# Expert phase: a small buffer for each tile's routing weight and target row, with the tile fetch ring released through it

A Trainium2 kernel in raw Bass, reviewed for correctness before it was run.

## The reference

~~~python
import numpy as np
import jax
import jax.numpy as jnp
def _softmax(x, axis=-1):
    return jax.nn.softmax(x, axis=axis)
def _gelu(x):
    return jax.nn.gelu(x, approximate=True)
def _silu(x):
    return jax.nn.silu(x)
def _sigmoid(x):
    return jax.nn.sigmoid(x)
def _layernorm(x, axis=-1, eps=1e-05):
    m = jnp.mean(x, axis=axis, keepdims=True)
    v = jnp.var(x, axis=axis, keepdims=True)
    return (x - m) / jnp.sqrt(v + eps)
def _scatter_add(tgt, idx, src, axis=0):
    return tgt.at[idx].add(src)
def _segment_sum(src, seg, n):
    return jax.ops.segment_sum(src, seg, n)
kernel_name = 'mk_decoder_postln_d1_seqx_r4_9f4146'
def setup_inputs(seed: int=0):
    np.random.seed(seed)
    _w = jnp.asarray
    def _rec_inputs():
        import jax
        import jax.numpy as jnp
        _rk = jax.random.key(seed)
        x = 7.22e-05 + 1 * jax.random.normal(jax.random.fold_in(_rk, 1), (8, 512, 256), jnp.float32)
        _lenS = 512 - jax.random.randint(jax.random.fold_in(_rk, 7), (8,), 0, max(1, 512 // 4) + 1, jnp.int32)
        _lenS2 = 512 - jax.random.randint(jax.random.fold_in(_rk, 8), (8,), 0, max(1, 512 // 4) + 1, jnp.int32)
        _ctx_1024P = jax.random.normal(jax.random.fold_in(_rk, 11), (8, 16, 256), jnp.float32)
        _ctx_1024c = jax.random.dirichlet(jax.random.fold_in(_rk, 511), 0.3 * jnp.ones((16,), jnp.float32), (8, 512))
        _ctx_1024t = jnp.einsum('bsk,bkd->bsd', _ctx_1024c, _ctx_1024P)
        _ctx_1024t = _ctx_1024t * jax.lax.rsqrt(jnp.mean(jnp.square(_ctx_1024t)) + 1e-12) * 0.953939
        ctx_1024 = 4.13588e-05 + 0.999923 * (_ctx_1024t + 0.3 * jax.random.normal(jax.random.fold_in(_rk, 611), (8, 512, 256), jnp.float32))
        fside_BxSxS2_0 = -1.47943e-05 + 1.00017 * jax.random.normal(jax.random.fold_in(_rk, 12), (8, 512, 512), jnp.float32)
        return (x, ctx_1024, fside_BxSxS2_0)
    x, ctx_1024, fside_BxSxS2_0 = _rec_inputs()
    def _L0_attn_setup():
        import jax, jax.numpy as jnp
        import numpy as np
        LN_EPS = 1e-05
        NUM_HEAD = 16
        key = jax.random.key(seed)
        ks = jax.random.split(key, 10)
        B, S, E = (2, 512, 256)
        sc = 0.02
        return {'x': jax.random.normal(ks[0], (B, S, E), jnp.float32), 'wq': jax.random.normal(ks[1], (E, E), jnp.float32) * sc, 'bq': jax.random.normal(ks[2], (E,), jnp.float32) * sc, 'wk': jax.random.normal(ks[3], (E, E), jnp.float32) * sc, 'bk': jax.random.normal(ks[4], (E,), jnp.float32) * sc, 'wv': jax.random.normal(ks[5], (E, E), jnp.float32) * sc, 'bv': jax.random.normal(ks[6], (E,), jnp.float32) * sc, 'wo': jax.random.normal(ks[7], (E, E), jnp.float32) * sc, 'bo': jax.random.normal(ks[8], (E,), jnp.float32) * sc, 'gamma': jnp.ones((E,), jnp.float32), 'beta': jnp.zeros((E,), jnp.float32)}
    _L0_attn_all = _L0_attn_setup()
    _L0_attn_in = {k: v for k, v in _L0_attn_all.items() if k in ('wq', 'bq', 'wk', 'bk', 'wv', 'bv', 'wo', 'bo', 'gamma', 'beta')}
    del _L0_attn_all
    def _L0_xattn_setup():
        import jax, jax.numpy as jnp
        import numpy as np
        D = 256
        key = jax.random.key(seed)
        ks = jax.random.split(key, 13)
        B, S, d = (4, 512, D)
        inp = {'q_in': jax.random.normal(ks[0], (B, S, d), jnp.float32), 'k_in': jax.random.normal(ks[1], (B, S, d), jnp.float32), 'v_in': jax.random.normal(ks[2], (B, S, d), jnp.float32), 'phi_risk': jax.random.normal(ks[3], (B, S, S), jnp.float32), 'phi_prio': jax.random.normal(ks[4], (B, S, S), jnp.float32), 'phi_impl': jax.random.normal(ks[5], (B, S, S), jnp.float32), 'Wq': jax.random.normal(ks[6], (d, d), jnp.float32) / np.sqrt(d), 'bq': jax.random.normal(ks[7], (d,), jnp.float32) * 0.01, 'Wk': jax.random.normal(ks[8], (d, d), jnp.float32) / np.sqrt(d), 'bk': jax.random.normal(ks[9], (d,), jnp.float32) * 0.01, 'Wv': jax.random.normal(ks[10], (d, d), jnp.float32) / np.sqrt(d), 'bv': jax.random.normal(ks[11], (d,), jnp.float32) * 0.01, 'beta_risk': jnp.float32(0.1), 'beta_prio': jnp.float32(0.1), 'beta_impl': jnp.float32(0.1)}
        return inp
    _L0_xattn_all = _L0_xattn_setup()
    _L0_xattn_in = {k: v for k, v in _L0_xattn_all.items() if k in ('Wq', 'bq', 'Wk', 'bk', 'Wv', 'bv', 'beta_risk', 'beta_prio', 'beta_impl')}
    del _L0_xattn_all
    def _L0_ffn_setup():
        import jax, jax.numpy as jnp
        import numpy as np
        TOP_K = 2
        key = jax.random.key(seed)
        ks = jax.random.split(key, 6)
        B, T, H, E, F = (2, 512, 256, 8, 1024)
        s = 0.02
        return {'hidden_states': jax.random.normal(ks[0], (B, T, H), dtype=jnp.float32), 'router_w': jax.random.normal(ks[1], (E, H), dtype=jnp.float32) * s, 'w1': jax.random.normal(ks[2], (E, F, H), dtype=jnp.float32) * s, 'b1': jax.random.normal(ks[3], (E, F), dtype=jnp.float32) * s, 'w2': jax.random.normal(ks[4], (E, H, F), dtype=jnp.float32) * s, 'b2': jax.random.normal(ks[5], (E, H), dtype=jnp.float32) * s}
    _L0_ffn_all = _L0_ffn_setup()
    _L0_ffn_in = {k: v for k, v in _L0_ffn_all.items() if k in ('router_w', 'w1', 'b1', 'w2', 'b2')}
    del _L0_ffn_all
    return {'x': x, 'ctx_1024': ctx_1024, 'fside_BxSxS2_0': fside_BxSxS2_0, 'L0_attn_wq': _L0_attn_in['wq'], 'L0_attn_bq': _L0_attn_in['bq'], 'L0_attn_wk': _L0_attn_in['wk'], 'L0_attn_bk': _L0_attn_in['bk'], 'L0_attn_wv': _L0_attn_in['wv'], 'L0_attn_bv': _L0_attn_in['bv'], 'L0_attn_wo': _L0_attn_in['wo'], 'L0_attn_bo': _L0_attn_in['bo'], 'L0_attn_gamma': _L0_attn_in['gamma'], 'L0_attn_beta': _L0_attn_in['beta'], 'L0_xattn_Wq': _L0_xattn_in['Wq'], 'L0_xattn_bq': _L0_xattn_in['bq'], 'L0_xattn_Wk': _L0_xattn_in['Wk'], 'L0_xattn_bk': _L0_xattn_in['bk'], 'L0_xattn_Wv': _L0_xattn_in['Wv'], 'L0_xattn_bv': _L0_xattn_in['bv'], 'L0_xattn_beta_risk': _L0_xattn_in['beta_risk'], 'L0_xattn_beta_prio': _L0_xattn_in['beta_prio'], 'L0_xattn_beta_impl': _L0_xattn_in['beta_impl'], 'L0_ffn_router_w': _L0_ffn_in['router_w'], 'L0_ffn_w1': _L0_ffn_in['w1'], 'L0_ffn_b1': _L0_ffn_in['b1'], 'L0_ffn_w2': _L0_ffn_in['w2'], 'L0_ffn_b2': _L0_ffn_in['b2']}
def reference(x, ctx_1024, fside_BxSxS2_0, L0_attn_wq, L0_attn_bq, L0_attn_wk, L0_attn_bk, L0_attn_wv, L0_attn_bv, L0_attn_wo, L0_attn_bo, L0_attn_gamma, L0_attn_beta, L0_xattn_Wq, L0_xattn_bq, L0_xattn_Wk, L0_xattn_bk, L0_xattn_Wv, L0_xattn_bv, L0_xattn_beta_risk, L0_xattn_beta_prio, L0_xattn_beta_impl, L0_ffn_router_w, L0_ffn_w1, L0_ffn_b1, L0_ffn_w2, L0_ffn_b2):
    import jax
    import jax.numpy as jnp
    def _L0_attn_ref(x, wq, bq, wk, bk, wv, bv, wo, bo, gamma, beta):
        import jax, jax.numpy as jnp
        import numpy as np
        LN_EPS = 1e-05
        NUM_HEAD = 16
        B, S, E = x.shape
        H = NUM_HEAD
        D = E // H
        Q = x @ wq + bq
        K = x @ wk + bk
        V = x @ wv + bv
        Q = Q.reshape(B * H, S, D)
        K = K.reshape(B * H, S, D)
        V = V.reshape(B * H, S, D)
        scores = jnp.einsum('bqd,bkd->bqk', Q, K) / jnp.sqrt(jnp.float32(D))
        attn = jax.nn.softmax(scores, axis=-1)
        ctx = jnp.einsum('bqk,bkd->bqd', attn, V)
        ctx = ctx.reshape(B, S, E)
        out = ctx @ wo + bo
        out = out + x
        mu = jnp.mean(out, axis=-1, keepdims=True)
        var = jnp.var(out, axis=-1, keepdims=True)
        out = (out - mu) * jax.lax.rsqrt(var + LN_EPS) * gamma + beta
        return out
    def _L0_xattn_ref(q_in, k_in, v_in, phi_risk, phi_prio, phi_impl, Wq, bq, Wk, bk, Wv, bv, beta_risk, beta_prio, beta_impl):
        import jax, jax.numpy as jnp
        import numpy as np
        D = 256
        d = q_in.shape[-1]
        scale = jnp.asarray(d, q_in.dtype) ** (-0.5)
        Q = q_in @ Wq.T + bq
        K = k_in @ Wk.T + bk
        V = v_in @ Wv.T + bv
        att = jnp.einsum('bsd,btd->bst', Q, K) * scale
        att = att + beta_risk * phi_risk + beta_prio * phi_prio - beta_impl * phi_impl
        w = jax.nn.softmax(att, axis=-1)
        return jnp.einsum('bst,btd->bsd', w, V)
    def _L0_ffn_ref(hidden_states, router_w, w1, b1, w2, b2):
        import jax, jax.numpy as jnp
        import numpy as np
        TOP_K = 2
        x = hidden_states
        router_logits = jnp.einsum('bth,eh->bte', x, router_w)
        topk_values, topk_indices = jax.lax.top_k(router_logits, TOP_K)
        topk_weights = jax.nn.softmax(topk_values.astype(jnp.float32), axis=-1).astype(x.dtype)
        h1 = jnp.einsum('bth,efh->btef', x, w1) + b1
        h1 = jax.nn.gelu(h1, approximate=False)
        expert_outputs = jnp.einsum('btef,ehf->bteh', h1, w2) + b2
        gather_idx = topk_indices[..., None]
        topk_expert_outputs = jnp.take_along_axis(expert_outputs, gather_idx, axis=2)
        mixed_output = jnp.sum(topk_expert_outputs * topk_weights[..., None], axis=2)
        return mixed_output
    x = _layernorm(x + _L0_attn_ref(x, L0_attn_wq, L0_attn_bq, L0_attn_wk, L0_attn_bk, L0_attn_wv, L0_attn_bv, L0_attn_wo, L0_attn_bo, L0_attn_gamma, L0_attn_beta), axis=-1)
    x = _layernorm(x + _L0_xattn_ref(x, ctx_1024, ctx_1024, fside_BxSxS2_0, fside_BxSxS2_0, fside_BxSxS2_0, L0_xattn_Wq, L0_xattn_bq, L0_xattn_Wk, L0_xattn_bk, L0_xattn_Wv, L0_xattn_bv, L0_xattn_beta_risk, L0_xattn_beta_prio, L0_xattn_beta_impl), axis=-1)
    x = _layernorm(x + _L0_ffn_ref(x, L0_ffn_router_w, L0_ffn_w1, L0_ffn_b1, L0_ffn_w2, L0_ffn_b2), axis=-1)
    return x
_drawn_inputs = setup_inputs
def setup_inputs(seed=0):
    import zlib
    import numpy as np
    out = dict(_drawn_inputs(seed))
    spreads = {'L0_attn_gamma': (1.0, 0.2), 'L0_attn_beta': (0.0, 0.1)}
    factors = {'fside_BxSxS2_0': 7.779,
     'L0_attn_wq': 8.0,
     'L0_attn_bq': 8.0,
     'L0_attn_wk': 8.0,
     'L0_attn_bk': 8.0,
     'L0_attn_wv': 8.0,
     'L0_attn_bv': 8.0,
     'L0_attn_wo': 8.0,
     'L0_attn_bo': 18.269,
     'L0_xattn_bq': 27.168,
     'L0_xattn_bk': 64.0,
     'L0_xattn_bv': 5.149,
     'L0_ffn_b1': 8.0,
     'L0_ffn_b2': 3.862}
    for name, (base, spread) in spreads.items():
        noise = np.random.default_rng([zlib.crc32(name.encode()), seed]).standard_normal(out[name].shape)
        drawn = base * np.exp(spread * noise) if base else spread * noise
        out[name] = jnp.asarray(drawn.astype(out[name].dtype))
    for name, factor in factors.items():
        out[name] = (out[name] * factor).astype(out[name].dtype)
    return out
~~~

## The kernel before

This version passed the check below.

Parts that the change does not touch are left out, as marked.

~~~python
from contextlib import ExitStack
import concourse.bass as bass
from concourse import mybir
F32 = mybir.dt.float32
BF16 = mybir.dt.bfloat16
FP16 = mybir.dt.float16
I32 = mybir.dt.int32
U32 = mybir.dt.uint32
ALU = mybir.AluOpType
ACT = mybir.ActivationFunctionType
AX = mybir.AxisListType
P = 128
E = 256
ET = E // P
HEADS = 4
HT = 32
G = 16
D = 16
S = 512
NJ = S // P
B = 8
T = B * S
UNITS = T // P
QB = S // P
TERMS = 6
KROWS = TERMS * D
VW = 50
NE = 8
FF = 1024
FC = FF // P
REGION = T + P
XW = E + 2
TILES = (2 * T + NE * (P - 1)) // P
DUMP = T
LAST = 4
GROUPS = UNITS // LAST
EPS = 1e-5
# ... lines 38 to 47 left out
def at(count):
    if not isinstance(count, Count):
        return count
    return count.add if isinstance(count.base, int) else count.base * count.mul + count.add
class Unit:
    def __init__(self, base, off, total=UNITS):
        self.base, self.off, self.total = base, off, total
        self.r = off % 4
        self.n = Count(base, 4, off)
        self.b = Count(base, 1, off // 4)
    def plus(self, k):
        return Unit(self.base, self.off + k, self.total)
    def fixed(self):
        return isinstance(self.base, int)
    def real(self):
        return not self.fixed() or 0 <= self.off < self.total
    def among_first(self, k):
        return self.fixed() and self.off < k
    def first(self):
        return self.fixed() and self.off == 0
def build_decoder(nc, a, out):
    ctx = ExitStack()
    with ctx:
        def sb(name, shape, dt):
            return ctx.enter_context(nc.sbuf_tensor("b_" + name, shape, dt))
        def ps(name, shape, dt):
            return ctx.enter_context(nc.psum_tensor("p_" + name, shape, dt))
        def sem(name):
            return ctx.enter_context(nc.semaphore("s_" + name))
        sorted_x = nc.dram_tensor("sorted_x", (NE * REGION + P, XW), F32).ap()
        sums = nc.dram_tensor("sums", (T + P, E), F32).ap()
# ... lines 79 to 145 left out
        x1t = sb("x1t", [P, ET, P], F32)
        qxt = sb("qxt", [P, ET, P], F32)
        kx = sb("kx", [P, 2 * ET * S], F32)
        vx = sb("vx", [P, 2 * QB * E], F32)
        nmx5 = sb("nmx5", [P, 2], F32)
        sum5 = sb("sum5", [P, 2], F32)
        y2 = sb("y2", [P, E], F32)
        pl = sb("pl", [P, 2, 2, XW], F32)
        x2t = sb("x2t", [P, ET, P], F32)
        lg = sb("lg", [P, NE], F32)
        top = sb("top", [P, 8], F32)
        topi = sb("topi", [P, 8], U32)
        topf = sb("topf", [P, 2], F32)
        oh = sb("oh", [P, 2, NE], F32)
        chosen = sb("chosen", [P, NE], BF16)
        gate = sb("gate", [P, 3], F32)
        base = sb("base", [P, NE], F32)
        ohb = sb("ohb", [P, 2, NE], F32)
        slotf = sb("slotf", [P, 2], F32)
        slot = sb("slot", [P, 2, 2], U32)
        cnt = sb("cnt", [P, NE], F32)
        w1 = arena1
        b1 = sb("b1", [P, NE * FC], F32)
        b2 = phi[:, :, :].rearrange("p u s -> p (u s)")
        pad = sb("pad", [P, XW], F32)
        iotap = sb("iotap", [P, 2], F32)
        starts = sb("starts", [P, NE], F32)
        padf = sb("padf", [P, NE], F32)
        padto = sb("padto", [P, NE], U32)
        cnt_i = sb("cnt_i", [1, 2, NE], I32)
        plan = sb("plan", [1, 4, NE], F32)
        tiles = sb("tiles", [1, TILES], F32)
        past = kx[0:1, 0:TILES * NE].rearrange("p (t e) -> p t e", e=NE)
        jump = kx[0:1, TILES * NE:2 * TILES * NE].rearrange("p (t e) -> p t e", e=NE)
        tabf = sb("tabf", [1, 3, TILES], F32)
        table = sb("table", [1, 2, TILES], I32)
        xg = sb("xg", [P, 4, XW], F32)
        w1f = arenaf[:, :].rearrange("p (a f) -> p a f", a=2)
        xgt = x1t, x2t
        hidden = [kx[:, 0:FC * P], kx[:, FC * P:2 * FC * P]]
        bw = sb("bw", [P, E], F32)
        yo = vx[:, 0:2 * E].rearrange("p (a e) -> p a e", a=2)
        tot = arena1[:, 0:UNITS * E].rearrange("p (u e) -> p u e", e=E)
        fout = arena1[:, UNITS * E:2 * UNITS * E].rearrange("p (u e) -> p u e", e=E)
        fst = sb("fst", [P, 2, LAST, 6], F32)
        fmv = sb("fmv", [P, 2, LAST, 2], F32)
        fve = sb("fve", [P, 2, LAST], F32)
        frs = sb("frs", [P, 2, LAST], F32)
        fnb = sb("fnb", [P, 2, LAST], F32)
        pm = ps("pm", [P, 2, S], F32)
        pe_ = ps("pe", [P, 2, S], F32)
        pv = ps("pv", [P, 2, S], F32)
        pz = ps("pz", [P, 2, S], F32)
        def zb(bank):
            return pz[:, bank, :].bitcast(BF16)
        VEND = 2 * NJ * VW
        mrow_t = pv[:, 0, VEND:VEND + P // 2].bitcast(BF16)
        scores8 = pv[:, 1, VEND:VEND + NE]
        prefix = pv[:, 1, VEND + NE:VEND + 2 * NE]
        totals = pv[:, 1, VEND + 2 * NE:VEND + 3 * NE]
        s_wf = sem("first_weights_loaded")
        s_w = sem("weights_loaded")
        s_k = sem("constants_made")
        s_c2 = sem("coef_made")
        s_xt = [sem(f"xt_loaded{g}") for g in range(4)]
        s_xp = [sem(f"x_phi_loaded{g}") for g in range(4)]
        s_pqk = sem("proj_qk_done")
        s_pvv = sem("proj_v_done")
        s_q32 = sem("q32_written")
        s_h = sem("high_parts")
        s_r = sem("first_rest")
        s_m = sem("middle_parts")
        s_xv = sem("value_parts")
        s_rep = sem("parts_replicated")
        s_tr = sem("stack_transposed")
# ... lines 221 to 245 left out
        s_x1te = sem("x1t_written")
        s_qt = sem("qx_done")
        s_qte = sem("qx_written")
        s_kt = sem("kx_done")
        s_kte = sem("kx_written")
        s_vt = sem("vx_done")
        s_vte = sem("vx_written")
        s_ph = sem("phi_scaled")
        s_s = sem("cross_scores")
        s_t = sem("cross_max")
        s_e5 = sem("cross_exp")
        s_pt = sem("cross_p_transposed")
        s_pte = sem("cross_pt_written")
        s_pv5 = sem("cross_values")
        s_l5 = sem("ln5_steps")
        s_rs5 = sem("rstd5")
        s_x2 = sem("x2_written")
        s_pl2 = sem("x2_second_copy")
        s_x2d = [sem(f"x2_stored{g}") for g in range(2)]
        s_x2t = sem("x2_transposed")
        s_x2te = sem("x2t_written")
        s_rt = sem("router_done")
        s_rc = sem("choice_steps")
        s_e2 = sem("gate_exp")
        s_pf = sem("prefix_done")
        s_rd = sem("slot_steps")
        s_sc = [sem(f"rows_scattered{g}") for g in range(2)]
        s_w1 = sem("w1_loaded")
        s_w2 = sem("w2_loaded")
        s_b = sem("expert_biases_loaded")
        s_pad = sem("pad_steps")
        s_padd = sem("pads_written")
        s_plan = sem("plan_steps")
        s_tab = sem("table_written")
        s_fx = [sem(f"tile_loaded{g}") for g in range(4)]
        s_ft = sem("tile_transposed")
        s_fxt = sem("tile_t_written")
        s_fw = sem("w1_fetched")
        s_fh = sem("hidden_banks")
        s_fg = sem("gelu_banks")
        s_fy = sem("expert_out")
        s_fb = sem("bias_weighted")
        s_fo = sem("result_written")
        s_fs = sem("results_scattered")
        s_rl = [sem(f"sums_loaded{g}") for g in range(GROUPS)]
        s_ln = sem("last_ln_steps")
        s_nb = sem("last_bias")
        s_lr = sem("last_rstd")
        s_ly = sem("first_half_normalised")
        s_la = sem("second_half_normalised")
        s_out = sem("output_stored")
        block = ctx.enter_context(nc.Block())
        first_loads = [(wqkv[:], a["wqkv"]), (bqkv[:], a["bqkv"].partition_broadcast(P))]
        loads = [
            (wo[:], a["wo"]), (wqx[:], a["wqx"]), (wkx[:], a["wkx"]), (wvx[:], a["wvx"]),
            (rw[:], a["rw"]), (bo[:], a["bo"].partition_broadcast(P)),
            (gamma[:], a["gamma"].partition_broadcast(P)), (beta[:], a["beta"].partition_broadcast(P)),
            (bvx[:], a["bvx"].partition_broadcast(P)), (bqx[:], a["bqx"]), (bkx[:], a["bkx"]),
            (betas[:, 0:1], a["beta_risk"].partition_broadcast(P)),
            (betas[:, 1:2], a["beta_prio"].partition_broadcast(P)),
            (betas[:, 2:3], a["beta_impl"].partition_broadcast(P)),
        ]
        NLOADS = 16 * len(loads)
        NCONST = 16
        STACKS = [8, 11, 12, 13]
        LEADS = dict(front=3, peak=2, row=1, soft=0, attn=-1, cross=-2, route=-3)
        def stages(i):
            return {name: Unit(i.base[name] if i.looped else 0, i.off + lead) for name, lead in LEADS.items()}
        def shared(u):
            return u.fixed() and UNITS - 2 <= u.off < UNITS
        class Iteration:
            def __init__(self, base, off):
                self.base, self.off, self.looped = base, off, base is not None
        def own(eng, b, most=6):
            copy = eng.alloc_register(f"stage_base{nc.next_id()}")
            eng.reg_mov(copy, b)
            return eng.snap(copy, min_val=1, max_val=most)
        def run(eng, iteration):
# ... lines 324 to 329 left out
            for n in range(28, 35):
                iteration(stages(Iteration(None, n)), n == 28)
        def run_tiles(eng, iteration):
            for n in range(-1, 4):
                iteration(Unit(0, n, TILES))
            with eng.Fori(1, (TILES - 2) // 4) as b:
                base = own(eng, b, (TILES - 2) // 4 - 1)
                for r in range(4):
                    iteration(Unit(base, r, TILES))
            for n in range(4 * ((TILES - 2) // 4), TILES + 1):
                iteration(Unit(0, n, TILES))
        @block.sync
        def _(sp):
            def load_t(u):
                if not u.real():
                    return
                if not (u.among_first(4)):
                    sp.wait_ge(s_vt, at(u.n - 3))
                sp.dma_start(xt[:, u.r], a["xt"][bass.ds(at(u.n), 1)].rearrange("o p e t -> p (o e) t")).then_inc(s_xt[u.r], 16)
                sp.dma_start(ct[:, u.r], a["ct"][bass.ds(at(u.n), 1)].rearrange("o p e t -> p (o e) t")).then_inc(s_xt[u.r], 16)
            with nc.allow_non_contiguous_dma(reason="bias columns"):
                for dst, src in first_loads:
                    sp.dma_start(dst, src).then_inc(s_wf, 16)
                load_t(Unit(0, 0))
                for dst, src in loads:
                    sp.dma_start(dst, src).then_inc(s_w, 16)
            def iteration(st_, _):
                load_t(st_["front"].plus(1))
                i = st_["soft"]
                if i.real():
                    if not (i.among_first(4)):
                        sp.wait_ge(s_ph, at(i.n - 3))
                    sp.dma_start(xin[:, i.r], a["x"][bass.ds(at(i.n), 1)].rearrange("o t e -> (o t) e")).then_inc(s_xp[i.r], 16)
                    sp.dma_start(phi[:, i.r], a["phi"][bass.ds(at(i.n), 1)].rearrange("o t e -> (o t) e")).then_inc(s_xp[i.r], 16)
                u = st_["route"]
                if u.real():
                    sp.wait_ge(s_x2, at(u.n + 1))
                    sp.dma_start(sums[bass.ds(at(u.n) * P, P), :], pl[:, u.r % 2, 0, 0:E]).then_inc(s_x2d[u.r % 2], 16)
                u = st_["row"]
                if u.real():
# ... lines 370 to 374 left out
                if u.real():
                    sp.wait_ge(s_xv, at(u.n + 1))
                    sp.nop(nofuse=True)
                    if not (u.among_first(4)):
                        sp.wait_ge(s_pv, at(4 * u.n - 12))
                    for hh in range(HEADS):
# ... lines 381 to 390 left out
                iteration(st_, entry)
                soft = st_["soft"]
                if not soft.fixed():
                    return
                if soft.off == UNITS - 3:
                    sp.wait_ge(s_vt, UNITS)
                    sp.wait_ge(s_tr, 4 * UNITS)
                    for g in range(4):
                        sp.wait_ge(s_vs[g], 256 * UNITS // 4)
                    load_w1(0, 1, 2, 3)
                if soft.off == UNITS - 2:
                    sp.wait_ge(s_mxq, 16 * UNITS)
                    sp.wait_ge(s_qkt, 16 * (UNITS - 2))
                    load_w1(4)
                    load_w2(6)
                if soft.off == UNITS - 1:
                    sp.wait_ge(s_pv, 4 * UNITS - 3)
                    load_w2(0)
                    sp.wait_ge(s_pv, 4 * UNITS - 2)
                    load_w2(1, 4)
                    sp.wait_ge(s_qkt, 16 * UNITS)
                    load_w1(5)
                    load_w2(7)
                if soft.off == UNITS:
                    sp.wait_ge(s_pv, 4 * UNITS - 1)
                    load_w2(2)
                    sp.wait_ge(s_pv, 4 * UNITS)
                    load_w1(6)
                    load_w2(3, 5)
            load_w1(7)
            sp.dma_start(b1[:].rearrange("p (e c) -> p e c", e=NE), a["b1"]).then_inc(s_b, 16)
            run(sp, with_weights)
            sp.wait_ge(s_ph, UNITS)
            sp.dma_start(b2[:], a["b2"].partition_broadcast(P)).then_inc(s_b, 16)
            def fetch(t):
                if not t.real():
                    return
                if not t.among_first(4):
                    sp.wait_ge(s_fs, at(16 * t.n - 48))
                row = sp.value_load(table[0:1, 0, bass.ds(at(t.n), 1)], min_val=0, max_val=NE * REGION)
                expert = sp.value_load(table[0:1, 1, bass.ds(at(t.n), 1)], min_val=0, max_val=NE - 1)
                sp.wait_ge(s_padd, expert * 16 + 48)
                sp.dma_start(xg[:, t.r, :], sorted_x[bass.ds(row, P), :]).then_inc(s_fx[t.r], 16)
            sp.wait_ge(s_tab, 1)
            for g in range(2):
                sp.wait_ge(s_sc[g], 32 * UNITS // 2)
            fetch(Unit(0, 0, TILES))
            run_tiles(sp, lambda t: fetch(t.plus(2)))
            sp.wait_ge(s_fs, 16 * TILES)
            for g in range(GROUPS):
                sp.dma_start(tot[:, g * LAST:(g + 1) * LAST, :], sums[g * LAST * P:(g + 1) * LAST * P, :].rearrange("(u t) e -> t u e", t=P)).then_inc(s_rl[g], 16)
            for g in range(GROUPS):
                sp.wait_ge(s_ly, g + 1)
                sp.wait_ge(s_la, g + 1)
                sp.dma_start(out[g * LAST:(g + 1) * LAST].rearrange("u t e -> t u e"), fout[:, g * LAST:(g + 1) * LAST, :]).then_inc(s_out, 16)
            sp.wait_ge(s_out, 16 * GROUPS)
        @block.gpsimd
        def _(pool):
            for t, v in ((identf, 0.0), (identb, 0.0), (before, 1.0), (onesb, 1.0), (half, -0.5)):
                pool.memset(t[:], v).then_inc(s_k, 1)
            pool.memset(xv[:, :, 3 * D:3 * D + 1], 1.0).then_inc(s_k, 1)
            pool.memset(xv[:, :, 3 * D + 1:VW], 0.0).then_inc(s_k, 1)
            pool.memset(pad[:], 0.0).then_inc(s_k, 1)
            pool.iota(starts[:], [[REGION, NE]], base=0, channel_multiplier=0, allow_small_or_imprecise_dtypes=True)
            pool.iota(iotap[:], [[DUMP, 2]], base=0, channel_multiplier=1, allow_small_or_imprecise_dtypes=True)
            pool.iota(tiles[:], [[1, TILES]], base=0, channel_multiplier=0, allow_small_or_imprecise_dtypes=True)
            pool.iota(iota8[:], [[1, NE]], base=0, channel_multiplier=0, allow_small_or_imprecise_dtypes=True)
            pool.iota(cnt[:], [[REGION, NE]], base=0, channel_multiplier=0, allow_small_or_imprecise_dtypes=True)
            pool.iota(ids[:], [[0, 2]], base=0, channel_multiplier=1, allow_small_or_imprecise_dtypes=True).then_inc(s_k, 1)
            pool.wait_ge(s_k, NCONST - 3)
            for t in (identf, identb):
                pool.affine_select(out=t[:], in_=t[:], compare_op=ALU.not_equal, fill=1.0, base=0,
                                   pattern=[[-1, P]], channel_multiplier=1).then_inc(s_k, 1)
            pool.affine_select(out=before[:], in_=before[:], compare_op=ALU.is_ge, fill=0.0, base=-1,
                               pattern=[[1, P]], channel_multiplier=-1).then_inc(s_k, 1)
            pool.wait_ge(s_w, NLOADS)
            pool.wait_ge(s_k, NCONST)
            def rstd(which, ready, count, done):
                pool.wait_ge(ready, at(count))
                pool.tensor_tensor(rs[:, which:which + 1], ve[:, which:which + 1], half[:], ALU.pow).then_inc(done, 1)
            def iteration(st_, _):
                soft, attn, route = st_["soft"], st_["attn"], st_["route"]
                if route.real():
                    rstd(2, s_l5, 5 * route.n + 5, s_rs5)
                for k in range(16):
# ... lines 476 to 481 left out
                        c0 = (hh * NJ + j) * S
                        pool.wait_ge(s_exp, at(16 * soft.n + k + 1))
                        pool.tensor_tensor(low[:, c0:c0 + S], prob[:, c0:c0 + S], prob_hi[:, 2 * c0 + 1:2 * c0 + 2 * S:2],
                                           ALU.subtract).then_inc(s_lo, 1)
                    if k == 4 and attn.real():
                        pool.wait_ge(s_xp[attn.r], at(32 * attn.b + 32))
                        if not attn.first():
                            pool.wait_ge(s_x1, at(attn.n))
                        pool.tensor_tensor(xb[:, 0, :], xin[:, attn.r, :], bo[:], ALU.add).then_inc(s_xb, 1)
                        pool.tensor_tensor(xb[:, 1, :], xin[:, attn.r, :], beta[:], ALU.add).then_inc(s_xb, 1)
                    if k == 13 and route.real():
                        pool.wait_ge(s_rd, at(7 * route.n + 7))
                        pool.wait_ge(s_pl2, at(route.n + 1))
                        g = route.r % 2
                        pool.nop(nofuse=True)
                        for c in range(2):
                            pool.indirect_dma_start(sorted_x, bass.IndirectOffsetOnAxis(ap=slot[:, g, c:c + 1], axis=0),
                                                    pl[:, g, c, :], None, bounds_check=NE * REGION + P - 1).then_inc(s_sc[g], 16)
            pool.wait_ge(s_pad, 1)
            pool.dma_start(sorted_x[NE * REGION:NE * REGION + P, :], pad[:]).then_inc(s_padd, 16)
            pool.dma_start(sums[DUMP:DUMP + P, :], pad[:, 0:E]).then_inc(s_padd, 16)
            run(pool, iteration)
            pool.wait_ge(s_pad, 3)
            for e in range(NE):
                pool.wait_ge(s_padd, 16 * (e + 2))
                pool.indirect_dma_start(sorted_x, bass.IndirectOffsetOnAxis(ap=padto[:, e:e + 1], axis=0),
                                        pad[:], None, bounds_check=NE * REGION + P - 1).then_inc(s_padd, 16)
            pool.wait_ge(s_padd, 16 * (NE + 2))
            for g in range(2):
                pool.wait_ge(s_x2d[g], 16 * UNITS // 2)
            def scatter(t):
                t = t.plus(-1)
                if t.real():
                    pool.wait_ge(s_fo, at(t.n + 1))
                    if not t.first():
                        pool.wait_ge(s_fs, at(16 * t.n))
                    pool.nop(nofuse=True)
                    pool.indirect_dma_start(sums, bass.IndirectOffsetOnAxis(ap=xg[:, t.r, E + 1:E + 2].bitcast(U32), axis=0),
                                            yo[:, t.r % 2, :], None, bounds_check=T + P - 1, compute_op=ALU.add).then_inc(s_fs, 16)
            run_tiles(pool, scatter)
            for g in range(GROUPS):
                pool.wait_ge(s_ln, 3 * g + 3)
                pool.tensor_tensor(frs[:, g % 2, :], fve[:, g % 2, :], half[:].to_broadcast([P, LAST]), ALU.pow).then_inc(s_lr, 1)
        @block.tensor
        def _(pe):
            pe.wait_ge(s_wf, 32)
            pe.wait_ge(s_k, NCONST)
            read = {}
            def wait_low(u, chunks):
                if shared(u):
                    pe.wait_ge(s_lo, 16 * (UNITS - 2) + 8 * (u.off - UNITS + 2) + chunks // 2)
                    pe.wait_ge(s_lod, 8 * (u.off - UNITS + 2) + chunks // 2)
                else:
                    pe.wait_ge(s_lo, at(16 * u.n + chunks))
            def bank(z, reader, count):
                if z in read:
                    pe.wait_ge(read[z][0], at(read[z][1]))
                read[z] = (reader, count)
            def side(k, st_):
                front, peak, row, attn = st_["front"], st_["peak"], st_["row"], st_["attn"]
                cross, route = st_["cross"], st_["route"]
                if k == 0 and front.real():
                    pe.wait_ge(s_xt[front.r], at(32 * front.b + 32))
                    bank(0, s_q32, 2 * front.n + 1)
                    for e in range(ET):
                        last = nc.tensor.matmul(pz[:, 0, :], xt[:, front.r, e, :], wqkv[:, e, 0:2 * E], start=e == 0, stop=e == ET - 1)
                    last.then_inc(s_pqk, 1)
                if k == 1 and front.real():
                    bank(1, s_q32, 2 * front.n + 2)
                    for e in range(ET):
                        last = nc.tensor.matmul(pz[:, 1, 0:E], xt[:, front.r, e, :], wqkv[:, e, 2 * E:3 * E], start=e == 0, stop=e == ET - 1)
                    last.then_inc(s_pvv, 1)
                if k == 2 and cross.real():
                    pe.wait_ge(s_x1, at(cross.n + 1))
                    bank(0, s_x1te, cross.n + 1)
# ... lines 557 to 585 left out
                if k == 6 and cross.real():
# ... lines 587 to 589 left out
                    for e in range(ET):
                        last = nc.tensor.matmul(pz[:, 0, :], qxt[:, e, :], kx[:, bass.ds(par * (ET * S) + e * S, S)], start=e == 0, stop=e == ET - 1)
                    last.then_inc(s_s, 1)
                if k == 7 and attn.real():
# ... lines 594 to 632 left out
                if k == 14 and cross.real():
# ... lines 634 to 637 left out
                    for j in range(QB):
                        last = nc.tensor.matmul(pz[:, 0, 0:E], p5t[:, j, :], vx[:, bass.ds(par * (QB * E) + j * E, E)], start=j == 0, stop=j == QB - 1)
                    last.then_inc(s_pv5, 1)
                if k == 15 and peak.real():
# ... lines 642 to 645 left out
            def iteration(st_, entry):
                peak, soft = st_["peak"], st_["soft"]
                if entry:
                    read[0] = (s_l5, 5 * st_["cross"].plus(-1).n + 2)
                    read[1] = (s_vte, st_["peak"].plus(-1).n + 1)
                for k in range(16):
                    hh, j = divmod(k, NJ)
# ... lines 653 to 692 left out
            def tile(t):
                n = t.plus(1)
                if n.real():
                    pe.wait_ge(s_fx[n.r], at(16 * n.b + 16))
                    if not n.among_first(2):
                        pe.wait_ge(s_fxt, at(n.n - 1))
                    for e in range(ET):
                        last = nc.tensor.transpose(pz[:, n.r % 2, e * P:e * P + P], xg[:, n.r, e * P:e * P + P], identf[:])
                    last.then_inc(s_ft, 1)
                if t.real():
# ... lines 703 to 706 left out
                    for c in range(FC):
                        if c % 4 == 0 and not t.among_first(2):
                            pe.wait_ge(s_fg, at(2 * t.n - 3 + c // 4))
                        for e in range(ET):
# ... lines 711 to 713 left out
                        if c % 4 == 3:
                            last.then_inc(s_fh, 1)
                o = t.plus(-1)
                if o.real():
                    expert = pe.value_load(table[0:1, 1, bass.ds(at(o.n), 1)], min_val=0, max_val=NE - 1)
                    if not o.among_first(2):
                        pe.wait_ge(s_fo, at(o.n - 1))
                    for c in range(FC):
                        if c % 4 == 0:
                            pe.wait_ge(s_fg, at(2 * o.n + 1 + c // 4))
                        last = nc.tensor.matmul(pv[:, o.r % 2, 0:E], hidden[o.r % 2][:, c * P:c * P + P],
                                                arena2[:, bass.ds(expert * (FC * E) + c * E, E)], start=c == 0, stop=c == FC - 1)
                    last.then_inc(s_fy, 1)
            run_tiles(pe, tile)
        @block.scalar
        def _(act):
# ... lines 730 to 736 left out
            def side(k, st_):
                front, peak, row, attn = st_["front"], st_["peak"], st_["row"], st_["attn"]
                cross, route = st_["cross"], st_["route"]
                if k == 5 and row.real():
                    act.wait_ge(s_mt, at(row.n + 1))
                    if not row.first():
                        act.wait_ge(s_mr[row.plus(-1).r], at(48 * row.plus(-1).b + 48))
                    act.activation(mrow[0:48, :], mrow_t[0:48, :], ACT.Copy).then_inc(s_mrow, 1)
                if k == 3 and route.real():
                    act.wait_ge(s_x2, at(route.n + 1))
                    act.activation(pl[:, route.r % 2, 1, 0:E], pl[:, route.r % 2, 0, 0:E], ACT.Copy).then_inc(s_pl2, 1)
                if k == 3 and front.real():
                    act.wait_ge(s_q32, at(2 * front.n + 2))
                    if not front.first():
                        before_ = front.plus(-1)
                        act.wait_ge(s_tr, at(4 * front.n))
                        act.wait_ge(s_vs[before_.r], at(256 * before_.b + 256))
# ... lines 754 to 778 left out
                if k == 6 and peak.real():
                    if peak.first():
                        act.wait_ge(s_w, NLOADS)
                    act.wait_ge(s_kt, at(peak.n + 1))
                    if not peak.among_first(8) and peak.r == 0:
                        act.wait_ge(s_s, at(4 * peak.b - 4))
                    par = at(peak.b) % 2
                    for m in range(ET):
                        last = act.activation(kx[:, bass.ds(par * (ET * S) + m * S + peak.r * P, P)], pz[:, 1, m * P:m * P + P],
                                              ACT.Identity, bias=bkx[:, m:m + 1])
                    last.then_inc(s_kte, 1)
# ... lines 790 to 834 left out
            def tile(t):
                if not t.real():
                    return
                expert = act.value_load(table[0:1, 1, bass.ds(at(t.n), 1)], min_val=0, max_val=NE - 1)
                if not t.among_first(2):
                    act.wait_ge(s_fy, at(t.n - 1))
                for c in range(FC):
                    if c % 4 == 0:
                        act.wait_ge(s_fh, at(2 * t.n + 1 + c // 4))
                    last = act.activation(hidden[t.r % 2][:, c * P:c * P + P], (pm, pe_)[t.r % 2][:, c // 4, (c % 4) * P:(c % 4) * P + P],
                                          ACT.Gelu, bias=b1[:, bass.ds(expert * FC + c, 1)])
                    if c % 4 == 3:
                        last.then_inc(s_fg, 1)
            run_tiles(act, tile)
            for g in range(GROUPS):
                act.wait_ge(s_nb, g + 1)
# ... lines 851 to 855 left out
        def _(dve):
            for g in range(4):
                dve.memset(ks[g][KROWS:KROWS + 3, :], 1.0).then_inc(s_k, 1)
            dve.wait_ge(s_k, NCONST)
            dve.tensor_copy(pad[:, E + 1:E + 2].bitcast(I32), iotap[:, 1:2]).then_inc(s_pad, 1)
            dve.wait_ge(s_wf, 32)
            def groups(t):
# ... lines 863 to 881 left out
            def prompt(k, st_):
# ... lines 883 to 889 left out
                if k == 0 and row.real():
                    dve.wait_ge(s_vt, at(row.n + 1))
                    par = at(row.b) % 2
                    dve.tensor_tensor(vx[:, bass.ds(par * (QB * E) + row.r * E, E)], pz[:, 1, 0:E], bvx[:], ALU.add).then_inc(s_vte, 1)
                if k == 0 and cross.real():
                    dve.wait_ge(s_rs2, at(cross.n + 1))
                    if not cross.among_first(2):
                        dve.wait_ge(s_x1t, at(cross.n - 1))
                    dve.tensor_scalar(x1[:, cross.r % 2, :], z1[:], mv[:, 1, 0:1], rs[:, 1:2], ALU.subtract, ALU.mult).then_inc(s_x1, 1)
# ... lines 899 to 904 left out
                if k == 2 and route.real():
                    g = route.r % 2
                    dve.wait_ge(s_rs5, at(route.n + 1))
                    if not (route.among_first(2)):
                        old = route.plus(-2)
                        uses = 2 * old.b + old.r // 2
                        dve.wait_ge(s_x2d[g], at(16 * uses + 16))
# ... lines 912 to 940 left out
            def side(k, st_):
# ... lines 942 to 990 left out
                if k == 12 and route.real():
# ... lines 992 to 1006 left out
                    dve.tensor_tensor(pl[:, g, 1, E:E + 1], gate[:, 1:2], pl[:, g, 0, E:E + 1], ALU.mult).then_inc(s_rd, 1)
                    dve.tensor_copy(pl[:, g, :, E + 1].bitcast(I32), ids[:]).then_inc(s_rd, 1)
                    dve.tensor_scalar(ids[:], ids[:], float(P), None, ALU.add)
                if k == 13 and attn.real():
# ... lines 1011 to 1050 left out
            step(4)
            dve.tensor_scalar(plan[:, 3, :], plan[:, 1, :], -float(P), float(REGION), ALU.mult, ALU.add).then_inc(s_plan, 1)
            dve.tensor_copy(plan[:, 2, 0:1], plan[:, 1, 0:1]).then_inc(s_plan, 1)
            for e in range(1, NE):
                step(5 + e)
                dve.tensor_tensor(plan[:, 2, e:e + 1], plan[:, 2, e - 1:e], plan[:, 1, e:e + 1], ALU.add).then_inc(s_plan, 1)
            n0 = 5 + NE
            step(n0)
            tb = tiles[:].unsqueeze(2).to_broadcast([1, TILES, NE])
            dve.tensor_tensor(past[:], tb, plan[:, 2:3, :].to_broadcast([1, TILES, NE]), ALU.is_ge).then_inc(s_plan, 1)
            step(n0 + 1)
            dve.tensor_tensor(jump[:], past[:], plan[:, 3:4, :].to_broadcast([1, TILES, NE]), ALU.mult).then_inc(s_plan, 1)
            dve.tensor_reduce(tabf[:, 0, :], past[:], AX.X, ALU.add).then_inc(s_plan, 1)
            step(n0 + 2)
            dve.tensor_reduce(tabf[:, 1, :], jump[:], AX.X, ALU.add).then_inc(s_plan, 1)
            step(n0 + 4)
            dve.scalar_tensor_tensor(out=tabf[:, 2, :], in0=tiles[:], scalar=float(P), in1=tabf[:, 1, :], op0=ALU.mult, op1=ALU.add).then_inc(s_plan, 1)
            dve.tensor_scalar(table[:, 1, :], tabf[:, 0, :], float(NE - 1), None, ALU.min)
            step(n0 + 5)
            dve.tensor_scalar(table[:, 0, :], tabf[:, 2, :], float(NE * REGION), None, ALU.min).then_inc(s_tab, 1)
            dve.wait_ge(s_tab, 1)
            dve.wait_ge(s_w1, 16 * NE)
            dve.wait_ge(s_b, 32)
            def prepare(n):
                if not n.real():
                    return
                expert = dve.value_load(table[0:1, 1, bass.ds(at(n.n), 1)], min_val=0, max_val=NE - 1)
                if not n.among_first(2):
                    dve.wait_ge(s_fh, at(2 * n.n - 2))
                dve.tensor_copy(w1f[:, n.r % 2, :], w1[:, bass.ds(expert * (ET * FF), ET * FF)]).then_inc(s_fw, 1)
                dve.wait_ge(s_ft, at(n.n + 1))
                dve.tensor_copy(xgt[n.r % 2][:], pz[:, n.r % 2, 0:E].rearrange("p (e t) -> p e t", e=ET)).then_inc(s_fxt, 1)
            def tile(t):
                prepare(t.plus(1))
                o = t.plus(-1)
                if o.real():
                    expert = dve.value_load(table[0:1, 1, bass.ds(at(o.n), 1)], min_val=0, max_val=NE - 1)
                    w = xg[:, o.r, E:E + 1]
                    if not o.first():
                        dve.wait_ge(s_fo, at(o.n))
                    dve.tensor_scalar(bw[:], b2[:, bass.ds(expert * E, E)], w, None, ALU.mult).then_inc(s_fb, 1)
                    dve.wait_ge(s_fb, at(o.n + 1))
                    dve.wait_ge(s_fy, at(o.n + 1))
                    if not o.among_first(2):
                        dve.wait_ge(s_fs, at(16 * o.n - 16))
                    dve.scalar_tensor_tensor(out=yo[:, o.r % 2, :], in0=pv[:, o.r % 2, 0:E], scalar=w, in1=bw[:],
                                             op0=ALU.mult, op1=ALU.add).then_inc(s_fo, 1)
            run_tiles(dve, tile)
            for g in range(GROUPS + 1):
                if g < GROUPS:
                    i = g % 2
                    dve.wait_ge(s_rl[g], 16)
                    if g >= 2:
                        dve.wait_ge(s_la, g - 1)
                    for u in range(LAST):
                        last = dve.bn_stats(fst[:, i, u, :], tot[:, g * LAST + u, :])
                    last.then_inc(s_ln, 1)
                    dve.wait_ge(s_ln, 3 * g + 1)
                    for u in range(LAST):
                        last = dve.bn_aggr(fmv[:, i, u, :], fst[:, i, u, :])
                    last.then_inc(s_ln, 1)
                    dve.wait_ge(s_ln, 3 * g + 2)
                    dve.tensor_scalar(fve[:, i, :], fmv[:, i, :, 1], EPS, None, ALU.add).then_inc(s_ln, 1)
                if g > 0:
                    g, i = g - 1, (g - 1) % 2
                    dve.wait_ge(s_lr, g + 1)
                    dve.scalar_tensor_tensor(out=fnb[:, i, :], in0=fmv[:, i, :, 0], scalar=-1.0, in1=frs[:, i, :],
                                             op0=ALU.mult, op1=ALU.mult).then_inc(s_nb, 1)
                    for u in range(LAST // 2):
                        last = dve.tensor_scalar(fout[:, g * LAST + u, :], tot[:, g * LAST + u, :], fmv[:, i, u, 0:1], frs[:, i, u:u + 1],
                                                 ALU.subtract, ALU.mult)
                    last.then_inc(s_ly, 1)
    return nc
def kernel(**inputs):
    import numpy as np
    import concourse.bacc as bacc
    from concourse.bass_utils import run_bass_kernel_spmd
    def units_transposed(x):
        return x.reshape(UNITS, P, ET, P).transpose(0, 3, 2, 1)
    def weight(w):
        return w.reshape(ET, P, -1).transpose(1, 0, 2)
    g = {k: np.asarray(v) for k, v in inputs.items()}
    arrays = {
        "x": g["x"].reshape(UNITS, P, E),
        "xt": units_transposed(g["x"]),
# ... lines 1136 to 1160 left out
    for name, x in arrays.items():
        sent[f"in_{name}"] = np.ascontiguousarray(x)
        tensors[name] = nc.dram_tensor(f"in_{name}", x.shape, mybir.dt.from_np(x.dtype), kind="ExternalInput").ap()
    out = nc.dram_tensor("out_x", (UNITS, P, E), F32, kind="ExternalOutput").ap()
# ... lines 1165 to 1168 left out
~~~

## The change

The expert phase loads sorted token tiles into the four slots of `xg`, and a slot used to stay occupied until the tile's result had been scatter-added to `sums`. The change copies the two trailing columns, gate weight and target row, into a new buffer `kept`. The slot can then be refilled once the tile has been transposed and copied. The sync engine waits on the new semaphore `s_fm` instead of the scatter semaphore `s_fs` and runs one tile further ahead. The vector engine and the scatter take weight and row index from `kept`.

~~~diff
--- before.py
+++ after.py
@@ -179,8 +179,9 @@
         jump = kx[0:1, TILES * NE:2 * TILES * NE].rearrange("p (t e) -> p t e", e=NE)
         tabf = sb("tabf", [1, 3, TILES], F32)
         table = sb("table", [1, 2, TILES], I32)
         xg = sb("xg", [P, 4, XW], F32)
+        kept = sb("kept", [P, 4, 2], F32)
         w1f = arenaf[:, :].rearrange("p (a f) -> p a f", a=2)
         xgt = x1t, x2t
         hidden = [kx[:, 0:FC * P], kx[:, FC * P:2 * FC * P]]
         bw = sb("bw", [P, E], F32)
@@ -279,8 +280,9 @@
         s_tab = sem("table_written")
         s_fx = [sem(f"tile_loaded{g}") for g in range(4)]
         s_ft = sem("tile_transposed")
         s_fxt = sem("tile_t_written")
+        s_fm = sem("tile_weights_kept")
         s_fw = sem("w1_fetched")
         s_fh = sem("hidden_banks")
         s_fg = sem("gelu_banks")
         s_fy = sem("expert_out")
@@ -424,19 +426,20 @@
             sp.dma_start(b2[:], a["b2"].partition_broadcast(P)).then_inc(s_b, 16)
             def fetch(t):
                 if not t.real():
                     return
-                if not t.among_first(4):
-                    sp.wait_ge(s_fs, at(16 * t.n - 48))
                 row = sp.value_load(table[0:1, 0, bass.ds(at(t.n), 1)], min_val=0, max_val=NE * REGION)
                 expert = sp.value_load(table[0:1, 1, bass.ds(at(t.n), 1)], min_val=0, max_val=NE - 1)
                 sp.wait_ge(s_padd, expert * 16 + 48)
+                if not t.among_first(4):
+                    sp.wait_ge(s_fm, at(t.n - 3))
                 sp.dma_start(xg[:, t.r, :], sorted_x[bass.ds(row, P), :]).then_inc(s_fx[t.r], 16)
             sp.wait_ge(s_tab, 1)
             for g in range(2):
                 sp.wait_ge(s_sc[g], 32 * UNITS // 2)
             fetch(Unit(0, 0, TILES))
-            run_tiles(sp, lambda t: fetch(t.plus(2)))
+            fetch(Unit(0, 1, TILES))
+            run_tiles(sp, lambda t: fetch(t.plus(3)))
             sp.wait_ge(s_fs, 16 * TILES)
             for g in range(GROUPS):
                 sp.dma_start(tot[:, g * LAST:(g + 1) * LAST, :], sums[g * LAST * P:(g + 1) * LAST * P, :].rearrange("(u t) e -> t u e", t=P)).then_inc(s_rl[g], 16)
             for g in range(GROUPS):
@@ -515,9 +518,9 @@
                     pool.wait_ge(s_fo, at(t.n + 1))
                     if not t.first():
                         pool.wait_ge(s_fs, at(16 * t.n))
                     pool.nop(nofuse=True)
-                    pool.indirect_dma_start(sums, bass.IndirectOffsetOnAxis(ap=xg[:, t.r, E + 1:E + 2].bitcast(U32), axis=0),
+                    pool.indirect_dma_start(sums, bass.IndirectOffsetOnAxis(ap=kept[:, t.r, 1:2].bitcast(U32), axis=0),
                                             yo[:, t.r % 2, :], None, bounds_check=T + P - 1, compute_op=ALU.add).then_inc(s_fs, 16)
             run_tiles(pool, scatter)
             for g in range(GROUPS):
                 pool.wait_ge(s_ln, 3 * g + 3)
@@ -1084,9 +1087,10 @@
                 prepare(t.plus(1))
                 o = t.plus(-1)
                 if o.real():
                     expert = dve.value_load(table[0:1, 1, bass.ds(at(o.n), 1)], min_val=0, max_val=NE - 1)
-                    w = xg[:, o.r, E:E + 1]
+                    w = kept[:, o.r, 0:1]
+                    dve.wait_ge(s_fm, at(o.n + 1))
                     if not o.first():
                         dve.wait_ge(s_fo, at(o.n))
                     dve.tensor_scalar(bw[:], b2[:, bass.ds(expert * E, E)], w, None, ALU.mult).then_inc(s_fb, 1)
                     dve.wait_ge(s_fb, at(o.n + 1))
@@ -1094,8 +1098,12 @@
                     if not o.among_first(2):
                         dve.wait_ge(s_fs, at(16 * o.n - 16))
                     dve.scalar_tensor_tensor(out=yo[:, o.r % 2, :], in0=pv[:, o.r % 2, 0:E], scalar=w, in1=bw[:],
                                              op0=ALU.mult, op1=ALU.add).then_inc(s_fo, 1)
+                n = t.plus(1)
+                if n.real():
+                    dve.tensor_copy(kept[:, n.r, 0:1], xg[:, n.r, E:E + 1])
+                    dve.tensor_copy(kept[:, n.r, 1:2].bitcast(I32), xg[:, n.r, E + 1:E + 2].bitcast(I32)).then_inc(s_fm, 1)
             run_tiles(dve, tile)
             for g in range(GROUPS + 1):
                 if g < GROUPS:
                     i = g % 2
~~~

## The check

The check is the build for the chip, then a run in the instruction-level simulator with its race detector on. The run must end, and the outputs must be finite and agree with the reference within bounds. The ways it can end:

A. it passes
B. a data race: two accesses to the same memory (SBUF, PSUM or DRAM) that nothing orders, a PSUM bank conflict among them
C. a semaphore race: a wait that different increments can meet, or an increment or clear that is not ordered with a wait and can change what the wait sees
D. deadlock or hang: instructions wait on each other for ever, whether the build finds the cycle, the simulator stops, or the run times out
E. NaN or inf turns up in an output or on the way
F. wrong values: finite, but they differ from the reference by more than the check allows
G. a read of memory that was never written or still holds another tile's data, or an access out of bounds
H. the build refuses the kernel: no space, an operand or instruction that the hardware rules do not allow, or a check of the builder such as low-precision accumulation
I. the chip stops the program with an error

## The review, before the run

Sizes first. `TILES` = (8192 + 1016) // 128 = 71. `run_tiles` gives n = -1..3, then a loop with b = 1..16 (n = 4..67), then n = 68..71.

**Fetch coverage.** `fetch` is called for 0 and 1, then for n + 3. That gives 2..6 from the prologue and 7..70 from the loop. The tail asks for 71..74, which `real()` rejects. Each tile is fetched once. A looped unit always counts as real, so its maximum matters: 4·16 + 3 + 3 = 70, the last valid index of `table`.

**Reuse of `xg`.** The fetch of tile k now waits `s_fm >= k - 3`, and `s_fm` reaches k - 3 when the copies for tile k - 4 finish.
- The readers of that slot are the PE transposes and the two DVE copies.
- DVE issues the copies for n after `prepare(n)`, which waits `s_ft >= n + 1`, so the transposes are finished too.
- The scatter and the gate multiply no longer read `xg`.
- The first copy has no increment. The second follows it on the same in-order engine, the pattern already used for `table[:, 1, :]` before `s_tab`.

**Read of `xg` by the copies.** PE waits `s_fx[n.r]` before the transposes, and DVE waits `s_ft`, so the load has landed.

**Reuse of `kept`, the place that deserves the least trust.** No wait is written next to the new copies. Slot n % 4 was last read by the scatter of tile n - 4, whose offsets come from `kept[:, t.r, 1:2]`.
- In the same `tile(t)`, n = t + 1 and o = t - 1 = n - 2.
- DVE has already executed `dve.wait_ge(s_fs, at(16 * o.n - 16))`, which is 16·(n - 3). That is exactly the scatters of tiles 0..n - 4.
- The wait is skipped only for o < 2, so n < 4, when the slot has no earlier user.
- For every n up to 70, o = n - 2 is real, so the wait always runs. There is no slack, but it holds.
- The pool waits `s_fs >= 16 * t.n` before each scatter, so the count cannot be filled by a later DMA.
- The old weight in column 0 was read by DVE itself. `s_fo >= o.n` = n - 2 covers tile n - 4.

**Reads of `kept`.** DVE waits `s_fm >= o.n + 1` before using the pointer scalar; that copy was issued in `tile(o - 1)`, two iterations earlier. The pool waits `s_fo >= t.n + 1`, and that increment comes from an instruction behind DVE's `s_fm` wait.

**Deadlock.** Fetch k needs the copies of k - 4. Those sit behind DVE's work on k - 6, which needs `s_fy` for k - 6 and `s_fs` for the scatters through k - 8. PE's step for that output transposes tile k - 4 and multiplies tile k - 5. Nothing needs tile k. DVE's wait on its own `s_fm` is always for an earlier iteration.

**Semaphores.** `s_fm` has one producer and ends at 71. Each `s_fx[g]` has one load in flight, because tile k is issued only after tile k - 4 was consumed. Dropping `s_fs` from `fetch` loses nothing: SP still waits `s_fs >= 16 * TILES` before loading `tot` over `w1`.

**Pads and sorted rows.** `s_padd >= expert * 16 + 48` is still waited before the load. Its `value_load`s simply move ahead of the slot wait.

**Dtypes and shapes.** The index is copied int32 to int32 with values up to 4223, exact in the fp32 datapath. The `U32` view has the same [P, 1] shape as before. All 128 partitions of `kept` are written before they are read. Slots agree across units: `Unit(base, -1).r` is 3 and `Unit(base, 4).r` is 0.

**Numerics and PSUM.** The arithmetic and bank use are unchanged.

**Space.** `kept` adds 32 bytes per partition in a tightly packed layout (`past`, `jump` and `b2` alias other tensors). Omitted allocations prevent an exact sum. One more semaphore should fit.

Chances: A 88%, B 4%, C 1%, D 1%, E 0.5%, F 1%, G 0.5%, H 3.5%, I 0.5%.

Forecast: A.

## The result

The version passed the check.

## An earlier try

An earlier version of this change failed with a data race:

~~~text
RaceCondition: Single-core race (core 0)
READ(b_kept) without proper synchronization with prior op WRITE(b_kept) which is DVE instruction #2544, but this READ is only synchronized with DVE instructions through #2543.
Prior Instruction I-12013 : DVE TensorCopy out=[dt.int32@b_kept_set:[[8, 128], [1, 2]]] in=[dt.int32@b_xg_set+256:[[1032, 128], [1, 2]]]  update:S[s_tile_weights_kept]++1
Current Instruction I-12061 : DVE TensorScalarPtr out=[dt.float32@b_bw_set:[[256, 128], [1, 256]]] in=[dt.float32@b_phi_set:R[DVE_tmp_12066][[2048, 128], [1, 256]], dt.float32@b_kept_set:[[8, 128], [1, 1]]] op0=AluOpType.mult reverse0=False op1=AluOpType.bypass reverse1=False apply_transpose=False is_tensor_scalar_addr=False is_scalar_tensor_tensor=False is_tensor_tensor_scan=False negate_second_output=False  update:S[s_bias_weighted]++1
~~~

From that version to this one:

~~~diff
--- before.py
+++ after.py
@@ -1083,30 +1083,32 @@
                 dve.tensor_copy(w1f[:, n.r % 2, :], w1[:, bass.ds(expert * (ET * FF), ET * FF)]).then_inc(s_fw, 1)
                 dve.wait_ge(s_ft, at(n.n + 1))
                 dve.tensor_copy(xgt[n.r % 2][:], pz[:, n.r % 2, 0:E].rearrange("p (e t) -> p e t", e=ET)).then_inc(s_fxt, 1)
             def tile(t):
                 prepare(t.plus(1))
                 o = t.plus(-1)
                 if o.real():
                     expert = dve.value_load(table[0:1, 1, bass.ds(at(o.n), 1)], min_val=0, max_val=NE - 1)
                     w = kept[:, o.r, 0:1]
+                    dve.wait_ge(s_fm, at(o.n + 1))
                     if not o.first():
                         dve.wait_ge(s_fo, at(o.n))
                     dve.tensor_scalar(bw[:], b2[:, bass.ds(expert * E, E)], w, None, ALU.mult).then_inc(s_fb, 1)
                     dve.wait_ge(s_fb, at(o.n + 1))
                     dve.wait_ge(s_fy, at(o.n + 1))
                     if not o.among_first(2):
                         dve.wait_ge(s_fs, at(16 * o.n - 16))
                     dve.scalar_tensor_tensor(out=yo[:, o.r % 2, :], in0=pv[:, o.r % 2, 0:E], scalar=w, in1=bw[:],
                                              op0=ALU.mult, op1=ALU.add).then_inc(s_fo, 1)
                 n = t.plus(1)
                 if n.real():
-                    dve.tensor_copy(kept[:, n.r, :].bitcast(I32), xg[:, n.r, E:E + 2].bitcast(I32)).then_inc(s_fm, 1)
+                    dve.tensor_copy(kept[:, n.r, 0:1], xg[:, n.r, E:E + 1])
+                    dve.tensor_copy(kept[:, n.r, 1:2].bitcast(I32), xg[:, n.r, E + 1:E + 2].bitcast(I32)).then_inc(s_fm, 1)
             run_tiles(dve, tile)
             for g in range(GROUPS + 1):
                 if g < GROUPS:
                     i = g % 2
                     dve.wait_ge(s_rl[g], 16)
                     if g >= 2:
                         dve.wait_ge(s_la, g - 1)
                     for u in range(LAST):
                         last = dve.bn_stats(fst[:, i, u, :], tot[:, g * LAST + u, :])
~~~

## Which parts matter

Each of these was run through the same check:

- the change without its part at lines 428 to 433 (from `if not t.among_first(4):`) of the kernel before: passed the check
- the change without its part at lines 519 to 519 (from `pool.indirect_dma_start(sums, bass.IndirectOffsetOnAxis(ap=xg[:, t.r, `) of the kernel before: failed with a data race ("RaceCondition: Single-core race (core 0) / READ(b_xg) without proper synchronization with prior op WRITE(b_xg) that updates s_tile_loaded0 to 32, but this READ only waited on s_tile_loaded0 >= 16. The prior op is SDMA packets on HWDGE queue of SP (qSPDynamicHW) engines 0,1,2,3,4,5,6,7,8,9,10,11,12,13,14,15 (#806 on engine 0). / Prior Instruction I-768 :  SP DMACopy out=[dt.float32@b_xg_set:[[1032, 128], [1, 258]], R64[SP_bcreg0_lo:SP_bcreg0_hi]] in=[dt.float32@sorted_x_set:R[SP_tmp_766][[258, 128], [1, 258]], R64[SP_bcreg0_lo:SP_bcreg0_hi]] queue=qSPDyna")
- the change without its part at lines 1088 to 1098 (from `w = xg[:, o.r, E:E + 1]`) of the kernel before: read memory that it had not written, or went out of bounds ("RuntimeError: Attempt to read data for sbuf tensor b_kept (id: 76) accessed memory that's uninitialized")

## Why

The riskiest places are the two ends of each `kept` slot: the read soon after the write, and the next write after the last read.

**Reading the weight just written.** The earlier try decides this. It read `kept` on the vector engine without waiting on `s_fm`, and the tool reported "this READ is only synchronized with DVE instructions through #2543" while the write was #2544. Its place can be counted.
- In `tile(-1)`, `o` is not real, so the copy into `xgt` is followed directly by the copy into `kept`.
- In `tile(1)`, `prepare(2)` waits for tile 2's transposes, and PE starts those after `pe.wait_ge(s_fxt, at(n.n - 1))`, which is 1: the `xgt` copy of tile 0. That is one instruction short of the `kept` copy.
- The wait on `s_fo` does not help, because it is under `if not o.first():`.

For every later tile, `s_fo >= o.n` covers the output of tile o - 1, which DVE issues after the `kept` copy of tile o. By this count only tile 0 was exposed. The line `dve.wait_ge(s_fm, at(o.n + 1))` now covers every tile. Its increment sits on the second copy, and the check accepted that as covering the first.

**Overwriting a slot.** The copies for n reuse the slot of n - 4, whose row index the scatter of n - 4 read. Earlier in the same `tile(t)`, with o = n - 2, DVE passes `dve.wait_ge(s_fs, at(16 * o.n - 16))`, which is 16·(n - 3): scatters 0 to n - 4. It is exact. Three slots, or the copies moved into `prepare` ahead of that wait, would leave one scatter uncovered (not run).

**Refilling `xg`.** Tile k's load waits `s_fm >= k - 3`, so the copies of tile k - 4 are finished. Those copies follow DVE's wait on `s_ft`, so the transposes are finished too. A count one lower would let the load run beside them (not run). With the old fetch wait restored the version still passed: the scatter of k - 4 comes after `s_fo`, which comes after the `s_fm` wait, so the old count is stricter. The new wait therefore permits an earlier refill; correctness did not need it.

**The scatter's index.** With the scatter still reading `xg`, the run failed with a race: a load raised `s_tile_loaded0` to 32 while the read had waited only for 16. At 16 per load, 32 is the second load of slot 0, tile 4. So once the slot is released at the copies, the index must come from `kept`.

**The copies themselves.** That part holds the copies, the `s_fm` wait and the weight's move to `kept`. Without it, the run read uninitialised `b_kept`: the scatter still takes its index there, and nothing else fills the buffer.

**Not settled.** The step from the earlier try added the wait and also split one int32 copy into an fp32 copy and an int32 copy. Neither was run alone. The tool text speaks only of ordering. The Trainium skill's page on VectorE perf modes says integer operands are converted and exact only below 2^24; row numbers up to 4223 are exact. Whether the single copy would have changed values was not run. No speed gain is shown either.

## On a chip

No chip run is shown, so timing and any gain from the earlier refill are open. The Trainium skill's VectorE page reports a `[P,1]` result read stale as the next instruction's scalar operand when no semaphore stands between them; here the `s_fm` wait stands between the copies and the multiply, which rests on the code.

## The review in hindsight

The forecast was right. The deciding step was to look for the missing guard on the new copies and find it in a wait meant for `yo`: "which is 16·(n - 3). That is exactly the scatters of tiles 0..n - 4." It also checked that the skip for o < 2 matches n < 4, where the slot has no earlier user.

It settled the read of `kept` by the `s_fm` wait, which is the line the earlier try lacked. It ranked slot reuse as the place of least trust, while the earlier try's failure was on that read; counting the first tile would have shown that only this line orders it, since the `s_fo` wait is skipped there.

One gap: on dtypes it discussed only the row index and did not say why the weight is copied as fp32 in an instruction of its own.

## What to carry to other kernels

When a ring slot is released earlier, list every late reader of that slot and move each one to the new buffer; one scatter left reading `xg` was enough for a race. When a new copy feeds a scalar operand on the same engine, look for a wait on that copy itself and count the first trip separately, because guards such as `if not o.first():` remove the waits that cover later trips. Where a new buffer has no wait of its own before reuse, work out which existing wait covers it and with what count.
